# A change to a kernel

A Trainium2 kernel in raw Bass. Each change is traced through the code before it is run; then its result is given, and at the end why.

## The inputs

From the reference program:

~~~python
kernel_name = 'mk_decoder_postln_d2_seqx_r8_f2d658'
~~~

The reference program's inputs, by name, type and shape:

~~~text
x: float32 [4, 256, 256]
ctx_512: float32 [4, 256, 64]
L0_attn_slope_rate: float32 [16, 1, 1]
L0_attn_W_qkvu: float32 [1024, 256]
L0_attn_W_out: float32 [256, 256]
L0_xattn_W_k: float32 [64, 64]
L0_xattn_b_k: float32 [64]
L0_xattn_ln_gamma: float32 [256]
L0_xattn_ln_beta: float32 [256]
L0_ffn_W_router: float32 [256, 8]
L0_ffn_W_gate: float32 [256, 688]
L0_ffn_W_up: float32 [256, 688]
L0_ffn_W_down: float32 [688, 256]
L0_ffn_sA_gate: float32 [256, 8]
L0_ffn_sB_gate: float32 [8, 688]
L0_ffn_sA_up: float32 [256, 8]
L0_ffn_sB_up: float32 [8, 688]
L0_ffn_sA_down: float32 [688, 8]
L0_ffn_sB_down: float32 [8, 256]
L0_ffn_A_gate: float32 [8, 256, 8]
L0_ffn_B_gate: float32 [8, 8, 688]
L0_ffn_A_up: float32 [8, 256, 8]
L0_ffn_B_up: float32 [8, 8, 688]
L0_ffn_A_down: float32 [8, 688, 8]
L0_ffn_B_down: float32 [8, 8, 256]
L0_ffn_expert_bias: float32 [8]
L1_attn_w_norm: float32 [256]
L1_attn_W_in: float32 [256, 1024]
L1_attn_conv_w: float32 [4, 512]
L1_attn_conv_b: float32 [512]
L1_attn_W_xp: float32 [512, 160]
L1_attn_W_dt: float32 [128, 512]
L1_attn_b_dt: float32 [512]
L1_attn_A_log: float32 [512, 16]
L1_attn_D: float32 [512]
L1_attn_W_out: float32 [512, 256]
L1_ffn_router_w: float32 [16, 256]
L1_ffn_w_gate: float32 [16, 256, 176]
L1_ffn_w_up: float32 [16, 256, 176]
L1_ffn_w_down: float32 [16, 176, 256]
L1_ffn_sh_gate: float32 [256, 704]
L1_ffn_sh_up: float32 [256, 704]
L1_ffn_sh_down: float32 [704, 256]
L1_ffn_sh_gate_w: float32 [256, 1]
~~~

## The kernel

This version passes the check below. Parts that the changes do not touch are left out, as marked.

~~~python
from contextlib import ExitStack
import concourse.bass as bass
from concourse import mybir
F32 = mybir.dt.float32
BF16 = mybir.dt.bfloat16
ALU = mybir.AluOpType
ACT = mybir.ActivationFunctionType
AX_X = mybir.AxisListType.X
P = 128
B, S, D = 4, 256, 256
TT, KT = S // P, D // P
H0, HD0 = 16, 16
CD = 64
E0, RANK, DFF = 8, 8, 688
E0S = E0 + 1
LR = E0S * RANK
MT0 = -(-DFF // P)
DI, NS, DTR, NCONV = 512, 16, 128, 4
DT = DI // P
NK = NS // 2
NSTEP = 2 * NK
NTURN = 12
RING = 5
HQ, HKV, HD1 = 32, 8, 8
HG = HQ // HKV
E1, TOP1, IE, ISH = 16, 4, 176, 704
MTE = E1 * IE // P
MTS = -(-ISH // P)
MT1 = MTE + MTS
MW_RING = 6
HID_RING = 4
PAIR_RING = 3
HALF = P // 2
NEG = -1e30
HW = 48
C_IDENT, C_DIST, C_CAUSAL, C_HEADMASK, C_PARTID, C_SLOPE, C_END = 0, 128, 384, 640, 648, 680, 696
V_WN, V_CW, V_CB, V_BDT, V_D, V_ALOG, V_BK, V_END = 0, 2, 18, 22, 26, 30, 94, 95
R_GAMMA, R_BETA, R_BK, R_EB, R_END = 0, 256, 512, 576, 584
PAIRS = [f"at{i}" for i in range(H0 // 2)]
FFN_G = [f"fg{m}" for m in range(MT0)]
STEPS = [f"s{n}" for n in range(NSTEP)]
BMAX = [f"bm{i}" for i in range(HQ // 2)]
BG = [f"bg{g}{c}" for g in range(HKV) for c in "ab"]
BE = [f"be{m}" for m in range(MT1)]
FRONT_A = ["load", "qkv"] + PAIRS + ["oa", "ob", "xa", "xb", "xc", "xd", "fa1", "fa2", "fa3"] + FFN_G + ["fd1", "fd2", "fd3", "m1"]
FRONT_B = ["m2", "m3", "m4", "m5", "d1", "d2", "d3", "d4"] + STEPS + ["u1", "u2"]
FRONT = FRONT_A[:-3] + ["m2", "fd2", "fd3", "m3", "m1"] + FRONT_B[2:]
BACK = ["bq1", "bq2", "bq3"] + BMAX[:9] + ["bn0"] + BMAX[9:] + BG[:1] + ["bn1"] + BG[1:] + ["ba1", "ba2", "br1", "br2"] + BE[:3] + ["br3"] + BE[3:] + ["bout"]
ROUTE = [ph for ph in BACK[:BACK.index("br3") + 1] if ph not in BE]
EXPERTS = BE + ["bout"]
FILL = {
# ... lines 52 to 59 left out
LATER = {
# ... lines 61 to 105 left out
SPIN_FRONT = {"ob": 0, "xa": 3, "xb": 3, "xc": 2, "fa1": 2, "fa2": 2, "fa3": 2, "fd1": 0, "fd2": 0, "m2": 3, "m3": 0}
SPIN_BACK = {"bq3": 2, "ba2": 0, "br2": 1, "br3": 1}
SPIN = [{"xa": 5, "xb": 2, "fa1": 18, "fa2": 2, "fd2": 4, "br2": 1}, {"xb": 1, "fa1": 2, "fa3": 5}, {"bq3": 2,
        "ba2": 2, "br2": 2}, {"ba2": 1}]
def merged(after, first, second):
    assert sum(after.values()) == len(second)
    rest, out = iter(second), []
    for item in first:
        out += [item] + [next(rest) for _ in range(after.get(item[1], 0))]
    return out
def plan(engine):
    out = [("F", ph, 0) for ph in FRONT_A]
    out += merged(FILL[engine], [("F", ph, 1) for ph in FRONT_A], [("F", ph, 0) for ph in FRONT_B])
    back = iter([("B", ph, b) for b in range(B) for ph in (BACK if b < B - 1 else EXPERTS)])
    parts = [[("F", ph, b + 1 if ph in FRONT_A else b) for ph in FRONT] for b in range(1, B - 1)]
    parts.append([("F", ph, B - 1) for ph in FRONT_B] + [("B", ph, B - 1) for ph in ROUTE])
    for part, after in zip(parts, LATER[engine]):
        for item in part:
            out += [item] + [next(back) for _ in range(after.get(item[1], 0))]
    return out + list(back)
class Place:
    def __init__(self, words, banks, xt, xb, xa, xp):
        self.F, self.xt, self.xb, self.xa, self.xp = banks, xt, xb, xa, xp
# ... lines 129 to 146 left out
    def __init__(self, q, ao, x5, xq, x5t, banks, down, stats):
        self.q_t, self.ao, self.x5, self.xq, self.x5t, self.K, self.down = q, ao, x5, xq, x5t, banks, down
        self.crs = ao[:, 0:2, :]
        self.thg = ao[:, 2:8, :].rearrange("p (r u) t -> p r (u t)", u=2)
        self.st6, self.mv, self.ve, self.rs = stats
class Steps:
    def __init__(self, sem, known, credit):
        self.sem, self.known, self.credit = sem, known, credit
        self.number, self.count, self.batch = {}, credit, 0
    def begin(self, b):
        self.batch = b
    def step(self, name=None):
        self.count += 1
        self.mark("end")
        if name is not None:
            self.mark(name)
        return self.sem
    def mark(self, name):
        self.number[name, self.batch] = self.count
    def at(self, name, b):
        if b < 0:
            return self.sem, self.credit
        return self.sem, self.known[name, b] if self.known else 1
    def last(self, b):
        return self.sem, self.count
    def end(self, b):
        return self.at("end", b)
def build(nc, ins, out, known):
    ctx = ExitStack()
    with ctx:
        def sb(name, shape, dt=F32):
            return ctx.enter_context(nc.sbuf_tensor(name, shape, dt))
        def sem(name):
            return ctx.enter_context(nc.semaphore(name))
        FA = E0 + 2 * LR
        FDN = D + LR
# ... lines 183 to 235 left out
        ve3, rs3 = sb("ve3", [P, 2 * TT]), sb("rs3", [P, 2 * TT])
        small = sb("small", [P, 16])
        lg0 = sb("lg0", [P, TT, E0])
        sc0 = sb("sc0", [P, TT, E0])
        bi0 = sb("bi0", [P, TT, 16])
        rp0 = sb("rp0", [P, TT, 16])
        v80 = sb("v80", [P, TT, 8])
        tr0 = sb("tr0", [P, TT, 8])
        w9 = sb("w9", [P, TT, E0S])
        u2 = sb("u2", [P, DT, S])
        sres = sb("sres", [P, DT, S])
        delta = sb("delta", [P, DT, S])
        du = sb("du", [P, DT, S])
        cs = du[:, :, :].rearrange("p d t -> p (d t)")[:, 0:C_END]
        bcp = sb("bcp", [P, S], BF16)
        arena = sb("arena", [P, 8192 + 2560])
        A_RING = 8
        acc = arena[:, 5664:6688]
        th_c = arena[:, 6688:7712]
        th_u = arena[:, 7712:8736]
        hb = arena[:, 0:4096].rearrange("p (r d n) -> p r d n", r=4, d=2)
        hb5 = arena[:, 9216:10240].rearrange("p (d n) -> p d n", d=2)
        b_rep = arena[:, 4096:8192].rearrange("p (k n) -> p k n", k=NK)
        yz = arena[:, 8192:9216].rearrange("p (d n) -> p d n", d=DT)
        dtr, bct, bcr = arena[:, 9216:9472], arena[0:32, 10240:10496], arena[0:32, 9728:9984]
        bcm = arena[0:32, 9984:10112].bitcast(BF16)
        x4 = sb("x4", [P, TT, D])
        c_tok = sb("c_tok", [P, TT, CD])
        kr = sb("kr", [P, TT, CD])
        v32 = sb("v32", [P, TT, HKV, 32])
        big = late[:, 4608:6656].bitcast(BF16)
# ... lines 267 to 286 left out
        banks_f = ctx.enter_context(nc.psum_tensor("F0", [P, 2048], F32))
        banks_k = ctx.enter_context(nc.psum_tensor("B0", [P, 2048], F32))
        F = [banks_f[:, 512 * i:512 * i + 512] for i in range(4)]
        K = [banks_k[:, 512 * i:512 * i + 512] for i in range(4)]
        places = [Place(late if b == 1 else arena, K if b == 1 else F, xt1 if b == 1 else xt, xb1 if b == 1 else xb,
                        xa2[b % 2], xp2[b % 2]) for b in range(B)]
        def place(b):
            return places[b]
# ... lines 295 to 303 left out
        def home(b):
            return homes[int(b == B - 1)]
        def two(bank):
            return bank[:, :].rearrange("p (t n) -> p t n", t=2)
        def halfword(bank):
            return bank[:, :].bitcast(BF16)
        names = ["pe_front", "act_front", "dve_front", "pool_front", "pe_back", "act_back", "dve_back", "pool_back"]
        steps = {n: Steps(sem(n), known.get(n), int(n.endswith("back"))) for n in names}
        pf, af, df, gf, pb, ab, db, gb = (steps[n] for n in names)
        consts_in = sem("consts_in")
        weights_in = sem("weights_in")
# ... lines 315 to 320 left out
        b_out = nc.dram_tensor("b_out", (B, NS, S), F32, kind="Internal").ap()
# ... lines 322 to 327 left out
        N_INIT, N_INIT_V, N_INIT_A = 13, 10, 17
        EARLY_A, EARLY_V = 8, 12
        LATE_CAUSAL = {2: (8, 10), 4: (10, 13), 6: (13, 16)}
        block = ctx.enter_context(nc.Block())
        def run(front, back, front_steps, back_steps, order):
            def go(stream, ph, b):
                (front_steps if stream == "F" else back_steps).begin(b)
                (front if stream == "F" else back)(b, ph)
            for stream, ph, b in order:
                go(stream, ph, b)
        def head(n):
            q, j = divmod(n, 4)
            return 8 * (q // 2) + 2 * j + q % 2
        def pair_banks(b, p):
            return F[0:2] if b == B - 1 and p % 2 else K[0:2]
        def pair_lag(b):
            return 2 if b == B - 1 else 1
        def pair_ring(b, p):
            return home(b).thg[:, p % PAIR_RING, :]
        def y_bank(b, dp):
            return K[2] if dp and not alone(b) else F[3]
        def part(b, n):
            return (n % NK, n // NK) if alone(b) else divmod(n, 2)
        def last_of(b, dp):
            return NK * dp + NK - 1 if alone(b) else NSTEP - 2 + dp
        def in_halves(n):
            return n % 2 == 1 and n < NSTEP - 1
        def state(n):
            r = n % RING
            if r == 4:
                return hb5
            return hb[:, r, :, :]
        def max_bank(b, n, i):
            return home(b).K[2 * (n % 2) + i]
        def max_banks(b, n):
            half = slice(1024 * (n % 2), 1024 * (n % 2) + 1024)
            return (banks_f if b == B - 1 else banks_k)[:, half].rearrange("p (i v t) -> p i v t", i=2, v=2)
        def minus_bank(b, i):
            return home(b).K[2]
        def later(b):
            return b > 0
        def alone(b):
            return b in (0, B - 1)
        def prepared(name, b):
            return gb.at(name, b - 1) if b else gf.at(name, 0)
        @block.sync
        def _(sp):
            sp.dma_start(cs, ins["consts"]).then_inc(consts_in, 16)
            def load_context(b):
                sp.dma_start(c_tok[:, :, :], ins["c_tok"][bass.ds(b, 1)].rearrange("o p t n -> p (o t) n"))\
                    .then_inc(c_in, 16)
            def load(b):
                row, qk = bass.ds(b, 1), KT * 2 * D
                sp.dma_start(x_t[:, :, :], ins["x_t"][row].rearrange("o p t n -> p (o t) n")).then_inc(xt_in, 16)
                sp.dma_start(w_l0[:, 0:qk], ins["w_l0"][:, 0:qk]).then_inc(qk_in, 16)
                sp.dma_start(w_l0[:, qk:], ins["w_l0"][:, qk:]).then_inc(l0_in, 16)
                sp.dma_start(x_tok[:, :, :], ins["x_tok"][row].rearrange("o p t n -> p (o t) n")).then_inc(x_in, 16)
                sp.dma_start(ctx_t[:, :], ins["ctx_t"][row].rearrange("o p n -> (o p) n")).then_inc(x_in, 16)
# ... lines 386 to 404 left out
            def refill(b, m):
                slot = m % MW_RING
                unit = m + MW_RING if m + MW_RING < MT1 else slot
                if unit > m or b < B - 1:
                    sp.wait_ge(*pb.at(f"down{m}", b))
                    sp.dma_start(mw[:, slot, :], ins["w_moe"][unit]).then_inc(mw_in[slot], 16)
            def back(b, ph):
                bk = home(b)
                if ph == "bq1":
                    if b == 0:
                        sp.wait_ge(*df.at("x3", 1))
                        for m in range(MW_RING):
                            sp.dma_start(mw[:, m, :], ins["w_moe"][m]).then_inc(mw_in[m], 16)
                if ph in BE and BE.index(ph) % 2 and BE.index(ph) >= 3:
                    p = BE.index(ph) // 2
                    for m in (2 * p - 2, 2 * p - 1):
                        refill(b, m)
                if ph == "bout":
                    refill(b, MT1 - 2)
                    refill(b, MT1 - 1)
                    sp.wait_ge(*db.at("y", b))
                    sp.dma_start(out[bass.ds(b, 1)].rearrange("o (t p) n -> p (o t) n", p=P), bk.x5[:, :, :])\
                        .then_inc(out_done, 16)
# ... lines 428 to 439 left out
        def _(pool):
# ... lines 441 to 451 left out
            g.memset(k_t[:, :, :, :], 0.0).then_inc(init, 1)
            pool.wait_ge(init, 11)
            g.memset(v32[:, :, :, HD1:HD1 + 1], 1.0).then_inc(init, 1)
            g.memset(bcp[:, :], 0.0).then_inc(init, 1)
            pool.wait_ge(init, N_INIT)
            for i, s_ in enumerate((pb, gb, db, ab)):
                g.memset(x4[:, 0, i:i + 1], 0.0).then_inc(s_.sem, s_.credit)
            def settle(st):
                g.tensor_tensor(idle_g[:, :], ones[:, :], ones[:, :], ALU.mult).then_inc(st.step(), 1)
            def rsqrt(dst, src, wait, steps_, name):
                pool.wait_ge(*wait)
                g.tensor_tensor(dst, src, minus_half[:, 0:src.shape[-1]], ALU.pow).then_inc(steps_.step(name), 1)
            def scan_input(b, n):
                k, dp = part(b, n)
                if dp == 0:
                    pool.wait_ge(rep_in[k], b * 16 + 16)
                if k == 0:
                    pool.wait_ge(*df.at(f"du{dp}", b))
                if n == 0:
                    for i in range(2):
                        g.tensor_tensor(state(0)[:, i, :].rearrange("p (s t) -> p s t", s=2),
                                        du[:, i, :].unsqueeze(1).to_broadcast([P, 2, S]),
                                        b_rep[:, 0, :].rearrange("p (s t) -> p s t", s=2), ALU.mult)\
                            .then_inc(gf.step(f"dbu0_{i}"), 1)
                    return
                if n == 4:
                    pool.wait_ge(*pf.at("dl1", b))
                if n >= RING:
                    pool.wait_ge(*pf.at(f"y{n - RING}", b))
                g.tensor_tensor(state(n).rearrange("p d (s t) -> p d s t", s=2),
                                du[:, 2 * dp:2 * dp + 2, :].unsqueeze(2).to_broadcast([P, 2, 2, S]),
                                b_rep[:, k, :].rearrange("p (s t) -> p s t", s=2).unsqueeze(1)
                                .to_broadcast([P, 2, 2, S]), ALU.mult)\
                    .then_inc(gf.step(f"dbu{n}"), 1)
            def pair_sum(b, n):
                pool.wait_ge(*df.at(f"hc{n}", b))
                h = state(n)
                g.tensor_tensor(h[:, :, 0:S], h[:, :, 0:S], h[:, :, S:2 * S], ALU.add)\
                    .then_inc(gf.step(f"half{n}"), 1)
            def prepare(b, st):
                pool.wait_ge(c_in, b * 16 + 16)
                pool.wait_ge(*pb.at("kt1", b - 1))
                pool.wait_ge(*pb.at("av7", b - 1))
                settle(st)
                if later(b):
# ... lines 497 to 503 left out
                def slot(j):
                    return k_sl[:, :, :, 8 * j:8 * j + 8]
                for part, slots in enumerate(((0, 2, 5), (1, 3), (4,))):
                    pool.wait_ge(*st.last(b))
                    settle(st)
                    for j in slots:
                        ins_ = g.tensor_copy(slot(j), kr3.unsqueeze(2).to_broadcast([P, TT * HKV, 2, HD1]))
                        ins_.then_inc(st.step("k_split" if part == 2 else None), 1)
                    if part < 2:
                        pool.wait_ge(*st.last(b))
                        settle(st)
                        g.tensor_tensor(kr3, kr3, slot(slots[0])[:, :, 0, :], ALU.subtract).then_inc(st.step(), 1)
            def front(b, ph):
                pl = place(b)
                if ph in PAIRS:
                    n = 2 * PAIRS.index(ph) + 1
                    h = head(n)
                    if n in (1, 9) and not later(b):
                        pool.wait_ge(init_v, 2 if n == 1 else 5)
                    pool.wait_ge(*af.at(f"c{n}", b))
                    a_ = pl.att[:, n % A_RING, :]
                    g.tensor_tensor(a_[:, 0:S], a_[:, 0:S], decay[:, h, :], ALU.mult).then_inc(gf.step(), 1)
                    g.tensor_tensor(a_[:, S:S + P], a_[:, S:S + P], decay[:, h, 0:P], ALU.mult)\
                        .then_inc(gf.step(f"a{n}"), 1)
                if ph == "ob":
                    rsqrt(rs[:, :], ve[:, :], df.at("ve_o", b), gf, "rs_o")
                    rsqrt(rs[:, :], ve[:, :], df.at("ve_ln1", b), gf, "rs_ln1")
                if ph == "xc":
                    rsqrt(rs[:, :], ve[:, :], df.at("ve_sim", b), gf, "rs_sim")
                if ph == "xd":
                    rsqrt(rs[:, :], ve[:, :], df.at("ve_ln2", b), gf, "rs_ln2")
                if ph == "fd3":
                    rsqrt(rs3[:, :], ve3[:, :], df.at("ve_ln3", b), gf, "rs_ln3")
                if ph == "m3" and not later(b):
                    prepare(b, gf)
                if ph == "d4":
                    scan_input(b, 0)
                    scan_input(b, 1)
                if ph in STEPS:
                    n = STEPS.index(ph)
                    if n + 2 < NSTEP:
                        scan_input(b, n + 2)
                    if n >= 1 and in_halves(n - 1):
                        pair_sum(b, n - 1)
                if ph == "u2":
                    rsqrt(rsu[:, :], veu[:, :], df.at("ve_ln4", b), gf, "rs_ln4")
            def back(b, ph):
                bk = home(b)
                if ph == "bq1" and b == 0:
                    pool.wait_ge(*df.at("x3", 1))
                    g.memset(q_sl[:, :, HW:], 0.0).then_inc(gb.step("zero_q0"), 1)
                if ph == "br1" and b < B - 1:
                    prepare(b + 1, gb)
                if ph == "ba2":
                    rsqrt(bk.rs[:, :], bk.ve[:, :], db.at("ve_ln5", b), gb, "rs_ln5")
                if ph in BE and BE.index(ph) % 2:
                    p = BE.index(ph) // 2
                    if p == 0:
                        pool.wait_ge(*ab.at("crs", b))
                    pool.wait_ge(*db.at(f"gu{p}", b))
                    if p == 0:
                        pool.wait_ge(*pb.at(f"down{MT1 - 1}", b - 1))
                    if p >= HID_RING // 2:
                        pool.wait_ge(*pb.at(f"down{2 * p + 1 - HID_RING}", b))
                    s = 2 * p % HID_RING
                    g.tensor_tensor(hid1[:, s:s + 2, :], pair_ring(b, p).rearrange("p (u t) -> p u t", u=2),
                                    bk.crs[:, int(2 * p >= MTE), :].unsqueeze(1).to_broadcast([P, 2, S]), ALU.mult)\
                        .then_inc(gb.step(f"hid{p}"), 1)
                if ph == "bout":
                    rsqrt(bk.rs[:, :], bk.ve[:, :], db.at("ve_ln6", b), gb, "rs_ln6")
            run(front, back, gf, gb, plan("POOL"))
        @block.scalar
        def _(act):
            a = nc.scalar
            act.wait_ge(consts_in, 16)
            def decays(first, last):
                for h in range(first, last):
                    a.activation(decay[:, h, :], cs[:, C_DIST:C_DIST + S], ACT.Exp,
                                 scale=cs[:, C_SLOPE + h:C_SLOPE + h + 1]).then_inc(init_a, 1)
            decays(0, EARLY_V)
            def copy(dst, src, steps_, name, **kw):
                a.activation(dst, src, ACT.Copy, **kw).then_inc(steps_.step(name), 1)
            def front(b, ph):
                pl = place(b)
                if ph == "qkv":
                    if not later(b):
                        act.wait_ge(init, 1)
                    if b >= 2:
# ... lines 592 to 596 left out
                    act.wait_ge(*pf.at("u", b))
                    copy(pl.us, pl.F[3][:, :], af, "us")
                    act.wait_ge(*pf.at("v", b))
                    v = pl.F[0][:, :].rearrange("p (t h c d) -> p t h c d", t=TT, c=2, d=HD0)
                    z = vz[:, :, :, :].rearrange("p t (h c) n -> p t h c n", c=2)
                    for c in range(2):
                        copy(z[:, :, :, c, c * HD0:c * HD0 + HD0], v[:, :, :, c, :], af, f"vz{c}")
                    if not later(b):
                        decays(EARLY_V, H0)
                        act.wait_ge(params_in, 48)
                        a.activation(a_neg[:, :], vec[:, V_ALOG:V_ALOG + DT * NS], ACT.Exp).then_inc(init_a, 1)
                if ph in PAIRS:
                    n = 2 * PAIRS.index(ph) + 1
                    if n >= A_RING:
                        act.wait_ge(*pf.at(f"av{(n - A_RING) // 4}", b))
# ... lines 612 to 622 left out
                if ph == "xb":
                    act.wait_ge(*pf.at("o_t", b))
                    copy(pl.o_t[:, :], pl.F[3][0:CD, 0:S], af, "o_t")
                if ph == "xd":
                    act.wait_ge(*df.at("nmx", b))
# ... lines 628 to 630 left out
                if ph == "fa1":
                    act.wait_ge(*pf.at("x2t", b))
                    copy(pl.xt[:, :, :], two(pl.F[0]), af, "x2t")
                if ph == "fa2":
                    act.wait_ge(*pf.at("rl", b))
                    a.activation(lg0[:, :, :], two(pl.F[1])[:, :, 0:E0], ACT.Tanh, scale=0.5)\
                        .then_inc(af.step("lg0"), 1)
                if ph == "fa3":
                    act.wait_ge(*pf.at("z_t", b))
                    copy(pl.z_t[:, :, :], two(pl.F[2])[0:LR, :, :], af, "z_t")
                if ph in FFN_G:
                    m = FFN_G.index(ph)
                    act.wait_ge(*pf.at(f"gu{m}", b))
                    if m >= 2:
# ... lines 645 to 648 left out
                if ph == "fd2":
                    act.wait_ge(*pf.at("zd_t", b))
                    copy(pl.zd_t, pl.F[0][0:LR, 0:S], af, "zd_t")
                if ph == "m2":
                    act.wait_ge(*pf.at("xnt", b))
                    for k in range(KT):
                        copy(xt[:, k, :], two(F[3])[:, k, :], af, f"xnt{k}", scale=vec[:, V_WN + k:V_WN + k + 1])
                if ph == "m3":
                    for i in range(2):
# ... lines 658 to 663 left out
                if ph in ("m4", "m5"):
                    i = ("m4", "m5").index(ph)
                    act.wait_ge(*df.at(f"conv{i}", b))
                    half = slice(512 * i, 512 * i + 512)
                    a.activation(u2[:, 2 * i:2 * i + 2, :].rearrange("p d t -> p (d t)"), acc[:, half], ACT.Silu)\
                        .then_inc(af.step(f"u2_{i}"), 1)
                if ph == "m5":
                    for i in range(2):
                        act.wait_ge(*pf.at(f"res{i}", b))
                        a.activation(sres[:, 2 * i:2 * i + 2, :].rearrange("p d t -> p (d t)"), F[3 - 3 * i][:, :],
                                     ACT.Silu).then_inc(af.step(f"sres{i}"), 1)
                if ph == "d1":
                    act.wait_ge(*pf.at("dtr", b))
                    copy(dtr[:, :], F[2][:, 0:S], af, "dtr")
                if ph == "d2":
                    for d in range(DT):
                        bank = F[3 - 3 * (d // 2)]
                        act.wait_ge(*pf.at(f"dl{d // 2}", b))
                        a.activation(delta[:, d, :], two(bank)[:, d % 2, :], ACT.Softplus,
                                     bias=vec[:, V_BDT + d:V_BDT + d + 1]).then_inc(af.step(f"delta{d // 2}"), 1)
                if ph == "d4":
                    act.wait_ge(*df.at("first", b))
                    scan_decay(b, 0)
                if ph in STEPS[:-1]:
                    scan_decay(b, STEPS.index(ph) + 1)
                if ph in STEPS and STEPS.index(ph) == NTURN + 1 and not alone(b):
                    act.wait_ge(*pf.at(f"y{NTURN - 1}", b))
                    for t, dst in enumerate((xt, xb)):
                        copy(dst[:, :, :].rearrange("p a n -> p (a n)"), y_bank(b, t)[:, :], af, f"yt{t}")
            def scan_decay(b, n):
                k, dp = part(b, n)
                if k == 0:
                    act.wait_ge(*af.at(f"delta{dp}", b))
                for i in range(2):
                    if n >= 1:
                        act.wait_ge(*df.at(f"scan{n - 1}_{i}", b))
                    d = 2 * dp + i
                    for s in range(2):
                        j = d * NS + 2 * k + s
                        ins_ = a.activation(two(F[i][:, :])[:, s, 1:S], delta[:, d, 1:S], ACT.Exp, scale=a_neg[:, j:j + 1])
                    ins_.then_inc(af.step(f"dA{n}_{i}"), 1)
            def back(b, ph):
                bk = home(b)
                if ph == "bq1":
                    act.wait_ge(*pb.at("kt0", b))
                    for v in range(2):
                        r = slice(64 * v, 64 * v + 64)
                        copy(k_t[r, 0:4, v, :], halfword(bk.K[0])[r, :].rearrange("p (g t) -> p g t", g=4), ab, "kt0")
                if ph == "bq2":
                    act.wait_ge(*(prepared("zero_q", b) if later(b) else gb.at("zero_q0", b)))
                    act.wait_ge(*df.at("x4", b))
                    xf = x4[:, :, :].rearrange("p t (h d) -> p (t h) d", d=HD1)
                    qf = bk.xq[:, :, :].rearrange("p t (h d) -> p (t h) d", d=HD1)
                    copy(q_sl[:, :, 0:8], xf, ab, "qh")
                    act.wait_ge(*db.at("qr", b))
                    copy(q_sl[:, :, 16:24], qf, ab, "qm")
                    act.wait_ge(*db.at("qr2", b))
                    copy(q_sl[:, :, 40:48], qf, ab, "ql")
                if ph == "bq3":
                    for i in (0, 2):
                        act.wait_ge(*pb.at(f"qt{i}", b))
                        copy(bk.q_t[:, 4 * i:4 * i + 4, :].rearrange("p h t -> p (h t)"), halfword(bk.K[i]), ab, f"qt{i}")
                if ph in ("bn0", "bn1"):
                    i = ("bn0", "bn1").index(ph)
                    act.wait_ge(*pb.at(f"nm{i}", b))
                    copy(nm_t[:, i, :], halfword(minus_bank(b, i))[0:HQ // 2, 0:S], ab, f"nm{i}")
                    act.wait_ge(*ab.last(b))
                    for v in range(2):
                        r = 64 * v + HW
                        act.dma_start(bk.q_t[r:r + 1, 8 * i:8 * i + 8, :], nm_t[8 * v:8 * v + 8, i, :]).then_inc(nm_in[i], 16)
                if ph in BG:
                    gi, half = divmod(BG.index(ph), 2)
                    for j in (2 * half, 2 * half + 1):
                        m = 4 * gi + j
                        act.wait_ge(*pb.at(f"sT{m}", b))
                        if gi >= 1:
                            act.wait_ge(*pb.at(f"av{gi - 1}" if half else f"avh{gi - 1}", b))
                        a.activation(probs[:, m % 4, :], bk.K[m % 2][:, :], ACT.Exp).then_inc(ab.step(f"p{m}"), 1)
                if ph == "br1":
                    act.wait_ge(*pb.at("x5t", b))
                    copy(bk.x5t[:, :, :], two(bk.K[0]), ab, "x5t")
                if ph == "br2":
                    act.wait_ge(*pb.at("lg", b))
                    copy(lg1[:, :, :], two(bk.K[3])[:, :, 0:E1 + 1], ab, "lg1")
                    act.wait_ge(*db.at("nm1", b))
                    for t in range(TT):
                        a.activation(pr1[:, t, 0:E1], lg1[:, t, 0:E1], ACT.Exp, bias=smb[:, t:t + 1],
                                     accum_out=smb[:, 2 + t:3 + t]).then_inc(ab.step(f"pr{t}"), 1)
                    a.activation(smb[:, 4:6], lg1[:, :, E1:E1 + 1].rearrange("p t o -> p (t o)"), ACT.Tanh, scale=0.5)\
                        .then_inc(ab.step("tsg"), 1)
                if ph == "br3":
                    act.wait_ge(*pb.at("route", b))
                    copy(bk.crs.rearrange("p m n -> p (m n)"), bk.K[3][:, :], ab, "crs", scale=0.5)
                if ph in BE and BE.index(ph) % 2 == 0:
                    p = BE.index(ph) // 2
                    act.wait_ge(*pb.at(f"g{p}", b))
                    if p >= PAIR_RING:
                        act.wait_ge(*gb.at(f"hid{p - PAIR_RING}", b))
                    a.activation(pair_ring(b, p), pair_banks(b, p)[0][:, :], ACT.Tanh, scale=0.5)\
                        .then_inc(ab.step(f"th{p}"), 1)
            run(front, back, af, ab, plan("ACT"))
        @block.tensor
        def _(pe):
            t_ = nc.tensor
            def mm(dst, lhsT, rhs, start, stop):
                return t_.matmul(dst, lhsT, rhs, start=start, stop=stop, skip_group_check=True)
            def spin(bank, count):
                for _ in range(count):
                    mm(bank[:, 0:S], ident[:, :], rows[:, 0:S], True, True)
            def turn(bank, src, steps_, name):
                for k in range(KT):
                    for t in range(TT):
                        last = t_.transpose(bank[:, k * S + t * P:k * S + t * P + P], src[:, t, k * P:k * P + P],
                                            ident[:, :])
                last.then_inc(steps_.step(name), 1)
            def project(bank, w, cols, src, steps_, name):
                for i, c in enumerate(cols):
                    for k in range(KT):
                        last = mm(bank[:, i * S:i * S + S], w[:, k, c:c + P], src[:, k, :], k == 0, k == KT - 1)
                last.then_inc(steps_.step(name), 1)
            def linear_av(b, q):
                pl = place(b)
                f, par = q // 2, q % 2
                for s in range(TT):
                    for j in range(4):
                        r = (4 * q + j) % A_RING
                        w = pl.att[:, r, 0:S] if s == 0 else pl.att[:, r, S:S + P]
                        last = t_.matmul(pl.F[3][32 * j:32 * j + 32, f * S + s * P:f * S + S],
                                         vz[:, s, 8 * f + 2 * j + par, :], w,
                                         start=(par == 0 and s == 0), stop=(par == 1 and s == 1),
                                         skip_group_check=True)
                last.then_inc(pf.step(f"av{q}"), 1)
            def spread(bank, j, name):
                for s in range(2):
                    last = mm(bank[:, s * S:s * S + S], pick[:, j + s:j + s + 1].to_broadcast([P, P]), bcp[:, :],
                              True, True)
                last.then_inc(pf.step(name), 1)
            def spread_c(b, n):
                if n == 0:
                    pe.wait_ge(*df.at("bcp", b))
                else:
                    pe.wait_ge(*df.at(f"hc{n - 1}", b))
                spread(F[2], NS + 2 * part(b, n)[0], f"c{n}")
            def gate_up(pl, m):
                for u, w in enumerate((wgate, wup) if m < MT0 - 1 else (wgate,)):
                    for k in range(KT):
                        mm(pl.F[3 * (m % 2)][:, u * S:u * S + S], w[:, k, m * P:m * P + P], pl.xt[:, k, :],
                           k == 0 and u == 0, False)
            def down0(pl, m):
                for t in range(TT):
                    r = P if m < MT0 - 1 else HALF
                    last = mm(pl.F[1 + t][:, 0:FDN], pl.hid0[0:r, m, t * P:t * P + P], wdown[0:r, m, :],
                              m == 0, m == MT0 - 1)
                return last
            def sum_states(b, n):
                k, dp = part(b, n)
                if n == 0:
                    pe.wait_ge(*af.at("delta0", b))
                if n == 0 and not alone(b):
                    pe.wait_ge(*db.at("x4_read", b - 1))
                if n < NSTEP - 1:
                    pe.wait_ge(*(gf.at(f"half{n}", b) if in_halves(n) else df.at(f"hc{n}", b)))
                parts = 1 if in_halves(n) else 2
                if alone(b) and n == NK:
                    pe.wait_ge(*df.at("y_read0", b))
                if n < NTURN and not alone(b):
                    for t in range(TT):
                        for i in range(2):
                            for s in range(parts):
                                c, d = s * S + t * P, (2 * dp + i) * P
                                last = t_.matmul(y_bank(b, t)[:, d:d + P], state(n)[:, i, c:c + P], ident[:, :],
                                                 start=(n == 0 and i == 0 and s == 0),
                                                 stop=(n >= NTURN - 2 and s == parts - 1),
                                                 is_transpose=True, skip_group_check=True)
                    last.then_inc(pf.step(f"y{n}"), 1)
                    return
                for i in range(2):
                    if n == NSTEP - 1:
                        pe.wait_ge(*df.at(f"hc{n}_{i}", b))
                    for s in range(parts):
                        last = mm(y_bank(b, dp)[:, i * S:i * S + S], ident[:, :], state(n)[:, i, s * S:s * S + S],
                                  alone(b) and k == 0 and i == 0 and s == 0, k == NK - 1 and s == parts - 1)
                last.then_inc(pf.step(f"y{n}"), 1)
            def turn_back(b):
                for t in range(TT):
                    pe.wait_ge(*af.at(f"yt{t}", b))
                for dp in range(2):
                    for i in range(2):
                        for t, src in enumerate((xt, xb)):
                            d = (2 * dp + i) * P
                            t_.matmul(y_bank(b, dp)[:, i * S + t * P:i * S + t * P + P],
                                      src[:, :, :].rearrange("p a n -> p (a n)")[:, d:d + P], ident[:, :],
                                      start=(i == 0 and t == 0), stop=False, is_transpose=True,
                                      skip_group_check=True)
            def scan_out(b, i):
                for d in (2 * i, 2 * i + 1):
                    pe.wait_ge(*df.at(f"yz{i}_{d % 2}", b))
                    for t in range(TT):
                        last = mm(F[0][:, t * D:t * D + D], yz[:, d, t * P:t * P + P], wmo[:, d, :],
                                  d == 0 and t == 0, d == DT - 1)
                return last
            def front(b, ph):
                pl = place(b)
                if not later(b):
                    if ph == "xa":
                        pe.wait_ge(init_v, N_INIT_V)
# ... lines 870 to 887 left out
                if ph in PAIRS:
# ... lines 889 to 903 left out
                    if i % 2 == 1 and i >= 3:
                        q = (i - 3) // 2
                        pe.wait_ge(*df.at(f"a{4 * q + 2}", b))
                        pe.wait_ge(*gf.at(f"a{4 * q + 3}", b))
                        linear_av(b, q)
                if ph == "oa":
# ... lines 910 to 913 left out
                    pe.wait_ge(*df.at("a14", b))
                    pe.wait_ge(*gf.at("a15", b))
                    linear_av(b, 3)
                    for t in range(TT):
# ... lines 918 to 1042 left out
            def attend(b, g, t):
                bk = home(b)
                if t == 0 and g >= 2:
                    pe.wait_ge(*db.at(f"ao{g - 2}", b))
                for j in range(4):
                    i, v = divmod(j, 2)
                    m = 4 * g + 2 * t + v
                    pe.wait_ge(*ab.at(f"p{m}", b))
                    last = t_.matmul(bk.K[2 + g % 2][32 * j:32 * j + 32, 0:S], v32[:, t, g, :],
                                     probs[:, m % 4, i * S:i * S + S], start=(t == 0), stop=(t == TT - 1),
                                     skip_group_check=True)
                last.then_inc(pb.step(f"av{g}" if t == TT - 1 else f"avh{g}"), 1)
            def expert_down(b, m):
                bk = home(b)
                pe.wait_ge(*gb.at(f"hid{m // 2}", b))
                for t in range(TT):
                    r = P if m < MT1 - 1 else HALF
                    last = mm(bk.down[:, t * D:t * D + D], hid1[0:r, m % HID_RING, t * P:t * P + P],
                              mw[0:r, m % MW_RING, 2 * D:3 * D],
                              m == 0 and t == 0, m == MT1 - 1)
                last.then_inc(pb.step(f"down{m}"), 1)
# ... lines 1064 to 1178 left out
        def _(dve):
# ... lines 1180 to 1183 left out
            def causal(first, last):
                dve.wait_ge(init_a, last)
                v.tensor_tensor(decay[:, first:last, :], decay[:, first:last, :],
                                cs[:, C_CAUSAL:C_CAUSAL + S].unsqueeze(1).to_broadcast([P, last - first, S]),
                                ALU.mult).then_inc(init_v, 1)
            causal(0, EARLY_A)
            dve.wait_ge(init_v, 2)
            def tables():
                v.tensor_copy(ident[:, :], cs[:, C_IDENT:C_IDENT + P]).then_inc(init_v, 1)
                v.tensor_copy(ident_bf[:, :], cs[:, C_IDENT:C_IDENT + P]).then_inc(init_v, 1)
                v.tensor_copy(pick[:, :], cs[:, C_PARTID:C_PARTID + 32]).then_inc(init_v, 1)
                dve.wait_ge(params_in, 48)
                v.tensor_copy(d_all[:, :], vec[:, V_D:V_D + DT]).then_inc(init_v, 1)
                dve.wait_ge(init_a, N_INIT_A)
                v.tensor_scalar(a_neg[:, :], a_neg[:, :], -1.0, None, ALU.mult).then_inc(init_v, 1)
                dve.wait_ge(init_v, N_INIT_V)
            def own(steps_, b):
                dve.wait_ge(*steps_.last(b))
            def settle():
                v.memset(idle_v[:, :], 0.0)
            def moments(b, src, steps_, st, mvt):
                own(steps_, b)
                for t in range(TT):
                    v.bn_stats(st[:, t, :], src[:, t, :]).then_inc(steps_.step(), 1)
                own(steps_, b)
                settle()
                for t in range(TT):
                    v.bn_aggr(mvt[:, t, :], st[:, t, :]).then_inc(steps_.step(), 1)
                own(steps_, b)
            def layernorm(b, src, dst, steps_, rsq, name, st, mvt, vet, rst):
                moments(b, src, steps_, st, mvt)
                v.tensor_scalar(vet[:, :], mvt[:, :, 1:2].rearrange("p t o -> p (t o)"), 1e-5, None, ALU.add)\
                    .then_inc(steps_.step(f"ve_{name}"), 1)
                dve.wait_ge(*rsq.at(f"rs_{name}", b))
                for t in range(TT):
                    v.tensor_scalar(dst[:, t, :], src[:, t, :], mvt[:, t, 0:1], rst[:, t:t + 1],
                                    ALU.subtract, ALU.mult).then_inc(steps_.step(), 1)
            def ln_front(b, dst, name, mark):
                layernorm(b, place(b).xp, dst, df, gf, name, st6, mv, ve, rs)
                df.mark(mark)
            def top(bi, v8, tr, rp, k, width, steps_, b):
                settle()
                for t in range(TT):
                    v.max(v8[:, t, :], bi[:, t, 0:width]).then_inc(steps_.step(), 1)
                own(steps_, b)
                v.tensor_copy(tr[:, :, 0:k], v8[:, :, 0:k]).then_inc(steps_.step(), 1)
                own(steps_, b)
                settle()
                for t in range(TT):
                    v.match_replace(rp[:, t, :], tr[:, t, :], bi[:, t, :], 2 * NEG).then_inc(steps_.step(), 1)
                own(steps_, b)
            def front(b, ph):
# ... lines 1236 to 1270 left out
                if ph == "ob":
                    dve.wait_ge(*pf.at("ssq", b))
                    v.tensor_scalar(ve[:, :], pl.F[2][:, 0:TT], 1.0 / D, 1e-6, ALU.mult, ALU.add)\
                        .then_inc(df.step("ve_o"), 1)
                    dve.wait_ge(*gf.at("rs_o", b))
                    dve.wait_ge(x_in, b * 32 + 32)
                    dve.wait_ge(*pf.at("wo", b))
# ... lines 1278 to 1281 left out
                if ph == "xc":
# ... lines 1283 to 1292 left out
                    for t in range(TT):
                        v.scalar_tensor_tensor(pl.en[:, t, :], two(pl.F[1])[:, t, :], mv[:, t, 0:1],
                                               rows[:, R_GAMMA:R_GAMMA + S], ALU.subtract, ALU.mult)\
                            .then_inc(df.step(), 1)
                    dve.wait_ge(*gf.at("rs_sim", b))
                    v.tensor_scalar(small[:, 8:10], rs[:, :], float(D) ** -0.5, None, ALU.mult).then_inc(df.step(), 1)
                    own(df, b)
# ... lines 1300 to 1361 left out
                if ph == "m1":
                    dve.wait_ge(*gf.at("rs_ln3", b))
                    for dst, r, name in ((pl.xa, 0, "xn"), (pl.xp, TT, "x3")):
                        for t in range(TT):
# ... lines 1366 to 1398 left out
                if ph in STEPS:
                    n = STEPS.index(ph)
                    for i in range(2):
                        h = state(n)[:, i, :]
                        dve.wait_ge(*af.at(f"dA{n}_{i}", b))
                        if n == 0:
                            dve.wait_ge(*df.at("first", b))
                            dve.wait_ge(*gf.at(f"dbu0_{i}", b))
                        elif i == 0:
                            dve.wait_ge(*gf.at(f"dbu{n}", b))
                        v.tensor_tensor_scan(h, F[i][:, :], h, 0.0, ALU.mult, ALU.add)\
                            .then_inc(df.step(f"scan{n}_{i}"), 1)
                    dve.wait_ge(*pf.at(f"c{n if alone(b) else n - n % 2}", b))
                    own(df, b)
                    h = state(n)
                    if n == NSTEP - 1:
                        for i in range(2):
                            v.tensor_tensor(h[:, i, :], h[:, i, :], F[2][:, :], ALU.mult)\
                                .then_inc(df.step(f"hc{n}_{i}"), 1)
                    else:
                        v.tensor_tensor(h, h, F[2][:, :].unsqueeze(1).to_broadcast([P, 2, 2 * S]), ALU.mult)\
                            .then_inc(df.step(f"hc{n}"), 1)
                    if alone(b) and n == NK + 1:
                        gated_output(b, 0)
                if ph == "u1":
                    if not alone(b):
                        gated_output(b, 0)
                    gated_output(b, 1)
                if ph == "u2":
                    xpf = pl.xp[:, :, :].rearrange("p t n -> p (t n)")
                    v.tensor_scalar(xpf, xpf, 2.0, None, ALU.mult).then_inc(df.step(), 1)
                    own(df, b)
                    dve.wait_ge(*pf.at("mo", b))
                    v.tensor_tensor(xpf, F[0][:, :], xpf, ALU.add).then_inc(df.step(), 1)
                    dve.wait_ge(*db.at("x4_read", b - 1))
                    layernorm(b, pl.xp, x4, df, gf, "ln4", st6u, mvu, veu, rsu)
                    df.mark("x4")
            def step_input(b, i):
                dve.wait_ge(*af.at(f"delta{i}", b))
                d = slice(2 * i, 2 * i + 2)
                v.tensor_tensor(du[:, d, :], delta[:, d, :], u2[:, d, :], ALU.mult).then_inc(df.step(f"du{i}"), 1)
            def gated_output(b, i):
                dve.wait_ge(*pf.at(f"y{last_of(b, i)}", b))
                for d in (2 * i, 2 * i + 1):
                    v.scalar_tensor_tensor(yz[:, d, :], u2[:, d, :], d_all[:, d:d + 1],
                                           two(y_bank(b, i))[:, d % 2, :], ALU.mult, ALU.add)\
                        .then_inc(df.step(f"y_read{i}"), 1)
                own(df, b)
                for d in (2 * i, 2 * i + 1):
                    v.tensor_tensor(yz[:, d, :], yz[:, d, :], sres[:, d, :], ALU.mult)\
                        .then_inc(df.step(f"yz{i}_{d % 2}"), 1)
            def back(b, ph):
# ... lines 1451 to 1473 left out
                if ph in BMAX:
                    n = BMAX.index(ph)
                    g, s = divmod(n, 2)
                    dve.wait_ge(*pb.at(f"ms{n}", b))
# ... lines 1478 to 1558 left out
def kernel(**inputs):
# ... lines 1560 to 1564 left out
    def tiles(w, rows_=None):
        k, n = w.shape
        t = -(-k // P)
        full = np.zeros((t * P, n), f)
        full[:k] = w
        return full.reshape(t, P, n).transpose(1, 0, 2)
    def wide(w, n):
        full = np.zeros((w.shape[0], n), f)
        full[:, :w.shape[1]] = w
        return full
    def flat(*parts):
        return np.ascontiguousarray(np.concatenate([p.reshape(p.shape[0], -1) for p in parts], axis=1))
    def lora_a(experts, shared):
        return np.concatenate([experts.transpose(1, 0, 2).reshape(shared.shape[0], -1), shared], axis=1)
    def lora_b(experts, shared):
        return np.concatenate([experts.reshape(-1, shared.shape[1]), shared], axis=0)
# ... lines 1581 to 1583 left out
        np.eye(P, dtype=f), np.minimum(p - m, 0).astype(f), (m >= p).astype(f),
        (p // HD0 == np.arange(8)[None, :]).astype(f), (p % 32 == np.arange(32)[None, :]).astype(f),
        np.broadcast_to(i["L0_attn_slope_rate"].reshape(1, -1), (P, H0))], axis=1)
    def column(v):
        return v.reshape(-1, P).T
# ... lines 1589 to 1616 left out
    def units(experts, shared):
        w = np.zeros((D, MT1 * P), f)
        w[:, :E1 * IE] = experts.reshape(E1, D, MTE, P // E1).transpose(1, 2, 0, 3).reshape(D, -1)
        w[:, E1 * IE:E1 * IE + ISH] = shared
        return w.reshape(KT, P, MT1, P).transpose(2, 1, 0, 3).reshape(MT1, P, -1)
# ... lines 1622 to 1633 left out
    def program(known):
        nc = bacc.Bacc("TRN2", target_bir_lowering=False, num_devices=1, dynamic_dma_scratch_size=1024)
        ins = {k: nc.dram_tensor("in_" + k, v.shape, mybir.dt.from_np(v.dtype), kind="ExternalInput").ap()
               for k, v in arrays.items()}
        out = nc.dram_tensor("y", (B, S, D), F32, kind="ExternalOutput").ap()
        return nc, build(nc, ins, out, known)
# ... lines 1640 to 1644 left out
~~~

## The check

Each version is built for the chip and then run in the instruction-level simulator with its race detector on. The run must end, and the outputs must be finite and agree with the reference within bounds. A version can fail by a data race, a semaphore race, a deadlock, NaN or inf, wrong values, a read of memory that it has not written, or a refusal by the build. The simulator fills memory that was never written with NaN and refuses most reads of bytes that still belong to an earlier tile.

## Change 1, to the kernel above

~~~diff
--- before.py
+++ after.py
@@ -248,6 +248,7 @@
         du = sb("du", [P, DT, S])
         cs = du[:, :, :].rearrange("p d t -> p (d t)")[:, 0:C_END]
         bcp = sb("bcp", [P, S], BF16)
+        c_copy = sb("c_copy", [P, 2 * S])
         arena = sb("arena", [P, 8192 + 2560])
         A_RING = 8
         acc = arena[:, 5664:6688]
@@ -350,8 +351,10 @@
             return (n % NK, n // NK) if alone(b) else divmod(n, 2)
         def last_of(b, dp):
             return NK * dp + NK - 1 if alone(b) else NSTEP - 2 + dp
-        def in_halves(n):
-            return n % 2 == 1 and n < NSTEP - 1
+        def in_halves(b, n):
+            return n % 2 == 1 and n < NSTEP - 1 and not alone(b)
+        def split(b, n):
+            return n % 2 == 1 and n < NSTEP - 1 and alone(b)
         def state(n):
             r = n % RING
             if r == 4:
@@ -543,8 +546,13 @@
                     n = STEPS.index(ph)
                     if n + 2 < NSTEP:
                         scan_input(b, n + 2)
-                    if n >= 1 and in_halves(n - 1):
+                    if n >= 1 and in_halves(b, n - 1):
                         pair_sum(b, n - 1)
+                    if n >= 1 and split(b, n - 1):
+                        pool.wait_ge(*df.at(f"scan{n - 1}_1", b))
+                        pool.wait_ge(*af.at(f"cc{n - 1}", b))
+                        h = state(n - 1)[:, 1, :]
+                        g.tensor_tensor(h, h, c_copy[:, :], ALU.mult).then_inc(gf.step(f"hp{n - 1}"), 1)
                 if ph == "u2":
                     rsqrt(rsu[:, :], veu[:, :], df.at("ve_ln4", b), gf, "rs_ln4")
             def back(b, ph):
@@ -684,6 +692,12 @@
                 if ph == "d4":
                     act.wait_ge(*df.at("first", b))
                     scan_decay(b, 0)
+                if ph in STEPS and split(b, STEPS.index(ph)):
+                    n = STEPS.index(ph)
+                    act.wait_ge(*pf.at(f"c{n}", b))
+                    if n >= 2:
+                        act.wait_ge(*gf.at(f"hp{n - 2}", b))
+                    copy(c_copy[:, :], F[2][:, :], af, f"cc{n}")
                 if ph in STEPS[:-1]:
                     scan_decay(b, STEPS.index(ph) + 1)
                 if ph in STEPS and STEPS.index(ph) == NTURN + 1 and not alone(b):
@@ -803,6 +817,8 @@
                     pe.wait_ge(*df.at("bcp", b))
                 else:
                     pe.wait_ge(*df.at(f"hc{n - 1}", b))
+                    if split(b, n - 1):
+                        pe.wait_ge(*af.at(f"cc{n - 1}", b))
                 spread(F[2], NS + 2 * part(b, n)[0], f"c{n}")
             def gate_up(pl, m):
                 for u, w in enumerate((wgate, wup) if m < MT0 - 1 else (wgate,)):
@@ -822,8 +838,10 @@
                 if n == 0 and not alone(b):
                     pe.wait_ge(*db.at("x4_read", b - 1))
                 if n < NSTEP - 1:
-                    pe.wait_ge(*(gf.at(f"half{n}", b) if in_halves(n) else df.at(f"hc{n}", b)))
-                parts = 1 if in_halves(n) else 2
+                    pe.wait_ge(*(gf.at(f"half{n}", b) if in_halves(b, n) else df.at(f"hc{n}", b)))
+                if split(b, n):
+                    pe.wait_ge(*gf.at(f"hp{n}", b))
+                parts = 1 if in_halves(b, n) else 2
                 if alone(b) and n == NK:
                     pe.wait_ge(*df.at("y_read0", b))
                 if n < NTURN and not alone(b):
@@ -1415,6 +1433,8 @@
                         for i in range(2):
                             v.tensor_tensor(h[:, i, :], h[:, i, :], F[2][:, :], ALU.mult)\
                                 .then_inc(df.step(f"hc{n}_{i}"), 1)
+                    elif split(b, n):
+                        v.tensor_tensor(h[:, 0, :], h[:, 0, :], F[2][:, :], ALU.mult).then_inc(df.step(f"hc{n}"), 1)
                     else:
                         v.tensor_tensor(h, h, F[2][:, :].unsqueeze(1).to_broadcast([P, 2, 2 * S]), ALU.mult)\
                             .then_inc(df.step(f"hc{n}"), 1)
~~~

### Trace

**1. The diff, hunk by hunk.**
- `c_copy = sb("c_copy", [P, 2 * S])`: a new F32 SBUF tensor, 512 elements, 2048 bytes per partition, single-buffered.
- `in_halves(b, n)` is now false for `alone(b)`. The new `split(b, n)` is true for odd n below 15 with b in (0, 3), so n = 1, 3, ..., 13.
- POOL, phase s_n: for split n-1, waits `scan{n-1}_1` and `cc{n-1}`, multiplies `state(n-1)[:, 1, :]` by `c_copy`, marks `hp{n-1}`.
- ACT, phase s_n: for split n, waits `c{n}` and, if n >= 2, `hp{n-2}`; copies `F[2]` to `c_copy`, marks `cc{n}`.
- PE `spread_c`: an extra wait on `cc{n-1}` when split.
- PE `sum_states`: an extra wait on `hp{n}`; `parts` becomes 2 for split n.
- DVE: for split n, multiplies only `h[:, 0, :]` by `F[2]`, marks `hc{n}`.

**2. Space.** `c_copy` costs 2048 bytes per partition. Many allocations are left out (lines 183 to 235, 267 to 286), so no total can be formed. The builder sets `dynamic_dma_scratch_size=1024` and lays `cs` over `du`, which suggests limited room. This remains an open risk, not a finding.

**3. Operands.** The ACT copy reads PSUM `F[2][:, :]` (512 F32, one bank) and writes SBUF: legal. The Pool multiply has `h` as a [P, 512] F32 slice of `arena` and `c_copy` as its second operand, both in SBUF, so the no-PSUM rule for GpSimd holds. The DVE multiply has one SBUF and one PSUM input. Both halves get the same C row, because the old instruction broadcast `F[2]` over the two i values. An F32 copy keeps the values.

**4. Who writes `state(n)[:, 1, :]` in trip n = 1, b = 0?** With `alone`, `part(0, 1)` is (1, 0). POOL fills state 1 with `dbu1`. DVE scans i = 0 and i = 1, marking `scan1_0` and `scan1_1`. DVE then runs `own(df, b)` and multiplies only half 0, marking `hc1`. POOL at phase s2 first does `scan_input(0, 4)` into `hb5`, then waits `scan1_1` and `cc1` and multiplies half 1. The two products touch disjoint columns. PE's `sum_states(0, 1)` waits `hc1` by the unchanged branch (now `df.at`, since `in_halves` is false) and then `hp1`. Both halves are final before PE reads.

**5. Can POOL refill a state before it is summed?** `scan_input(b, n)` for n >= 5 waits `y{n-5}`. For n = 6 that is `y1`, which follows `hp1`. In POOL's phase s4 the refill of state 6 % 5 = 1 therefore comes after the Pool product and the PE read. At the last split, 13, state 3 is multiplied in phase s14, when `n + 2 < NSTEP` is false and nothing is refilled. In each phase the neighbouring Pool write is to state n+2, three slots from n-1, so no alias arises.

**6. `c_copy` reuse.** `cc1` has no `hp` wait, `cc3` waits `hp1`, `cc13` waits `hp11`. Each overwrite follows the prior read. Between batches, `cc1` of b = 3 does not wait on `hp13` of b = 0. It waits `c1` of b = 3, issued on PE after `sum_states(0, 13)`, which waited `hp13`; the chain is carried by PE. The first reader waits `cc1`, so nothing unwritten is read.

**7. `F[2]` reuse.** `spread_c(b, n)` waits `hc{n-1}` (DVE read done) and, for split n-1, `cc{n-1}` (ACT read done). For c14 that is `hc13` and `cc13`; for c15, n-1 = 14 is not split and only DVE read it. So PE never overwrites while ACT still reads. For b = 1 and 2 `split` is false and `in_halves` keeps its old value.

**8. Do ACT and DVE read bank `F[2]` together?** ACT waits `c{n}` and copies the bank. DVE waits `c{n}`, after its two scans, and multiplies from it. Nothing orders the two reads. The Trainium skill's PSUM page says a ScalarE read and a VectorE read of one bank and quadrant at once also collide on hardware, raising an error and mostly returning wrong data. Thus a genuine hardware hazard exists. In practice `c{n}` follows `hc{n-1}`, so the copy tends to run while DVE scans `F[0]` and `F[1]`; that is tendency, not order. Whether the check counts two unordered reads is not settled by the printed lines. No write is involved, so as a memory race on bytes it is absent. This is the chief suspicion.

**9. Accumulation with `parts` = 2.** For b = 0, n = 1: four matmuls, start false since k = 1. For n = 7, k = 7: stop at s = 1. For n = 8, k = 0, unsplit, start on i = 0, s = 0 as before. Formerly `pair_sum` added the two halves on POOL for odd n; now PE adds them through `ident` in PSUM. The sum is the same apart from rounding order. POOL no longer runs `pair_sum` for these b, and its `half{n}` name is asked for only where `in_halves(b, n)` is true.

**10. Wait cycle, within a scan.** Trip n = 3: ACT `cc3` needs `c3` (PE, after `hc2`) and `hp1` (POOL phase s2, after `scan1_1`, `cc1`). ACT then does `scan_decay(4)`, waiting `scan3_*`; those need `dA3`, issued in the previous ACT phase. Middle, n = 9: `cc9` needs `hp7`, which needs `cc7` and `scan7_1`. POOL in phase s8 first waits `y5`, behind `hp5`. DVE's `gated_output(b, 0)` after `hc9` needs `y7`, behind `hp7`; PE's `y8` then needs `y_read0`. `hp7` depends on none of those. Last, n = 13: `cc13` needs `hp11` from phase s12, whose `scan_input(14)` waits `y9`, behind `hp9`. All edges go backward in n.

**11. Wait cycle, across streams.** ACT in s_n now needs POOL's phase s_{n-1}; formerly the DVE scan tied it to `dbu{n}` from POOL's s_{n-2}. `FILL` and `LATER` interleave other batches' phases differently per engine and are left out, as is PE's step order (lines 918 to 1042). The added dependence is one phase tighter; a cycle is possible but nothing shown forms one.

**12. Semaphores.** `hp`, `cc` and the remaining `hc` use the existing per-engine counters through `step`, one increment each; a single engine increments each counter. `cc{n}` is distinct from ACT's `c{n}` for pairs.

**13. Weighing.** No value, refill or overwrite fault was found. The riskiest new access is ACT's read of `F[2]`: its overwrite is closed by `pe.wait_ge(*af.at(f"cc{n - 1}", b))`, while its read beside DVE's read stays unordered. If the check counts that, B is met first; the unseen plan leaves some D, and the space some H. A pass is the likelier forecast.

Verdict before the run: it passes the check (chance of passing: 62 in 100).

### Result

The version failed with a data race.

~~~text
PsumBankConflict: PSUM bank conflict (core 0): DVE READ(F0) and the earlier Activation READ(F0) both use PSUM bank 2, partitions 0-31, and nothing orders them: the earlier instruction is Activation instruction #92 and engine DVE is only synchronized with Activation instructions through #90.
Prior Instruction I-1222 : ACT Activation wait:S[pe_front]>=87 out=[dt.float32@c_copy_set:[[512, 128], [1, 512]]] in=[dt.float32@F0_set+1024:[[2048, 128], [1, 512]], 0, 1, 0] func=ActivationFunctionType.Copy  update:S[act_front]++1
Current Instruction I-6987 : DVE TensorTensor wait:S[dve_front]>=196 out=[dt.float32@arena_set+1024:[[10752, 128], [1, 512]]] in=[dt.float32@arena_set+1024:[[10752, 128], [1, 512]], dt.float32@F0_set+1024:[[2048, 128], [1, 512]]] op=AluOpType.mult  update:S[dve_front]++1
~~~

## Trying a fix

Step 8 already found this. Activation #92, the copy into `c_copy`, reads `F0` at 1024, which is `F[2]`, bank 2. The DVE multiply on arena offset 1024, half 0 of state slot 1 (likely n = 1), reads it too, synchronized only through #90. Ordering is needed: ACT waiting `hc{n}` supplies it.

~~~diff
--- before.py
+++ after.py
@@ -698,4 +698,5 @@
                     if n >= 2:
                         act.wait_ge(*gf.at(f"hp{n - 2}", b))
+                    act.wait_ge(*df.at(f"hc{n}", b))
                     copy(c_copy[:, :], F[2][:, :], af, f"cc{n}")
                 if ph in STEPS[:-1]:
~~~

The copy now follows the DVE read that `hc{n}` marks, and `c{n+1}` still waits for both reads. `hc{n}` needs `c{n}` and both scans, never `cc{n}`. ACT already waits in the same phase for `scan{n}_1`, so the new edge closes no evident cycle. Pool still takes half the product. No space or count changes. Left are the tighter Pool-to-ACT edge in the unseen plan and faults that the race hid; a pass is likely. Chance of passing: 85 in 100.

The patched version passed the check.

The run confirms that ordering the two reads clears the conflict and that no second fault shows; the patched version was not run on a chip. It cures the fault, but gives up overlap: Pool's half, behind `cc{n}`, now also follows DVE's half of the same product, and `scan_decay(n + 1)` follows it too.

## Why change 1 failed

The rule that decides the case is in the message and in the Trainium skill's PSUM page: two engines on one bank and quadrant must be ordered, reads against reads included. That page measured a ScalarE read with a VectorE read raising `PSUM_COLLISION`, mostly with wrong data; this kernel was not run on a chip. Before the change only DVE read `F[2]` in the scan steps, and PE's wait for `hc{n-1}` ordered its next write.

The trace in hindsight. Step 8 found the pair and named it the chief suspicion, but left the rule open: "Whether the check counts two unordered reads is not settled by the printed lines. No write is involved". The skill page that the step itself cites includes reads against reads. Its "tends to run while DVE scans" was rightly called no order, yet step 13 forecast a pass all the same.

Step 10's closing "All edges go backward in n" is false: PE's `y8` waits `y_read0`, which DVE marks after `hc9`. That edge was there before the change. Step 7 is right that PE cannot overwrite the bank early; that protects against the write and leaves the two reads unordered. The deadlock doubt of step 11 and the space doubt of step 2 did not show in the patched version, which keeps `hp`, `cc` and `c_copy`.

To carry over. When a change adds a second engine's read of a PSUM bank that another engine already reads, look for a wait, direct or through a chain of other waits, that puts one read after the other; a common wait on the producer does not order the two reads against each other, and unordered read against read in one bank and quadrant counts as a conflict.
